# A change to a kernel

A Trainium2 kernel in Tile for eight cores. Each change is traced through the code before it is run; then its result is given, and at the end why.

## The inputs

From the reference program:

~~~python
kernel_name = 'mk_flamingo_gated_d1_seqx_r4_d19e44'
~~~

The reference program's inputs, by name, type and shape, before any split over the cores:

~~~text
x: bfloat16 [4, 512, 256]
ctx_768: bfloat16 [4, 1024, 192]
g_xattn: bfloat16 [1]
g_ffn: bfloat16 [1]
L0_xattn_Wq: bfloat16 [256, 256]
L0_xattn_bq: bfloat16 [256]
L0_xattn_Wk: bfloat16 [192, 256]
L0_xattn_bk: bfloat16 [256]
L0_xattn_Wv: bfloat16 [192, 256]
L0_xattn_bv: bfloat16 [256]
L0_xattn_Wo: bfloat16 [256, 256]
L0_xattn_bo: bfloat16 [256]
L0_ffn_norm_weight: bfloat16 [256]
L0_ffn_router_w: bfloat16 [8, 256]
L0_ffn_sw1: bfloat16 [256, 1024]
L0_ffn_sb1: bfloat16 [1024]
L0_ffn_sw2: bfloat16 [1024, 256]
L0_ffn_sb2: bfloat16 [256]
L0_ffn_ew1: bfloat16 [8, 256, 1024]
L0_ffn_eb1: bfloat16 [8, 1024]
L0_ffn_ew2: bfloat16 [8, 1024, 256]
L0_ffn_eb2: bfloat16 [8, 256]
~~~

## The kernel

This version passes the check below.

~~~python
import contextlib
import concourse.bass as bass
import concourse.tile as tile
from concourse import mybir
from concourse.masks import make_identity
BF = mybir.dt.bfloat16
F32 = mybir.dt.float32
I32 = mybir.dt.int32
U32 = mybir.dt.uint32
ACT = mybir.ActivationFunctionType
ALU = mybir.AluOpType
X = mybir.AxisListType.X
SCORE_LIMIT = 64.0
WHY = "the values are counts of at most 256 selected slots"
def input_shard_spec():
    return {
        "x": (("core_a", "core_b"), "hbm", None),
        "ctx_768": (("core_a", "core_b"), None, None),
    }
def kernel(tc, ins, outs):
    nc = tc.nc
    P = 128
    PE, AC, DV, PL = (mybir.EngineType.PE, mybir.EngineType.Activation, mybir.EngineType.DVE,
                      mybir.EngineType.Pool)
    V, A, G, T = nc.vector, nc.scalar, nc.gpsimd, nc.tensor
    with (
        tc.sbuf_pool(name="const", bufs=1) as cp,
        tc.sbuf_pool(name="wts", bufs=1) as wp,
        tc.sbuf_pool(name="work", bufs=1) as sb,
        tc.sbuf_pool(name="pp", bufs=6) as pp,
        tc.sbuf_pool(name="rot", bufs=3) as rot,
        tc.sbuf_pool(name="sl", bufs=1) as sl,
        tc.psum_pool(name="ps_s", bufs=2) as ps_s,
        tc.psum_pool(name="ps_o", bufs=1) as ps_o,
        tc.psum_pool(name="ps_h", bufs=2) as ps_h,
        tc.psum_pool(name="ps_m", bufs=1) as ps_m,
        tc.block(schedule_with_timeline_sim=True),
    ):
        x_sb = sb.tile([P, 2, 256], BF, name="x_sb")
        nc.sync.dma_start(out=x_sb[:], in_=ins["x"][0].rearrange("(t p) d -> p t d", p=P))
        ctx_sb = sb.tile([P, 8, 192], BF, name="ctx_sb")
        for n in range(2):
            nc.sync.dma_start(out=ctx_sb[:, 4 * n:4 * n + 4, :],
                              in_=ins["ctx_768"][0].rearrange("(p j) d -> p j d", j=8)[:, 4 * n:4 * n + 4, :])
        wk = cp.tile([96, 2, 256], BF, name="wk")
        nc.sync.dma_start(out=wk[:], in_=ins["L0_xattn_Wk"][:].rearrange("(k p) n -> p k n", p=96))
        brow0 = cp.tile([4, P], BF, name="brow0")
        nc.sync.dma_start(out=brow0[0:2, :], in_=ins["L0_xattn_bq"][:].rearrange("(r c) -> r c", c=P))
        nc.sync.dma_start(out=brow0[2:4, :], in_=ins["L0_xattn_bk"][:].rearrange("(r c) -> r c", c=P))
        wq = cp.tile([P, 2, 256], BF, name="wq")
        nc.sync.dma_start(out=wq[:], in_=ins["L0_xattn_Wq"][:].rearrange("(k p) n -> p k n", p=P))
        wv = cp.tile([96, 2, 256], BF, name="wv")
        nc.sync.dma_start(out=wv[:], in_=ins["L0_xattn_Wv"][:].rearrange("(k p) n -> p k n", p=96))
        gb = cp.tile([P, 2], BF, name="gb")
        nc.sync.dma_start(out=gb[:, 0:1], in_=ins["g_xattn"][:].partition_broadcast(P))
        nc.sync.dma_start(out=gb[:, 1:2], in_=ins["g_ffn"][:].partition_broadcast(P))
        brow = cp.tile([P, P], BF, name="brow")
        NB_SB1, NB_EB2, NB_BO, NB_BV, NB_SB2, NB_NW = 64, 72, 88, 90, 92, 94
        wo = cp.tile([P, 2, 280], BF, name="wo")
        rw8 = cp.tile([8, 256], BF, name="rw8")
        eb8 = cp.tile([8, 256], BF, name="eb8")
        nc.sync.dma_start(out=brow[NB_BO:NB_BO + 2, :], in_=ins["L0_xattn_bo"][:].rearrange("(r c) -> r c", c=P))
        nc.sync.dma_start(out=brow[NB_BV:NB_BV + 2, :], in_=ins["L0_xattn_bv"][:].rearrange("(r c) -> r c", c=P))
        nc.sync.dma_start(out=brow[NB_SB2:NB_SB2 + 2, :], in_=ins["L0_ffn_sb2"][:].rearrange("(r c) -> r c", c=P))
        nc.sync.dma_start(out=brow[NB_NW:NB_NW + 2, :],
                          in_=ins["L0_ffn_norm_weight"][:].rearrange("(r c) -> r c", c=P))
        nc.sync.dma_start(out=brow[0:64, :], in_=ins["L0_ffn_eb1"][:].rearrange("e (r c) -> (e r) c", c=P))
        nc.sync.dma_start(out=brow[64:72, :], in_=ins["L0_ffn_sb1"][:].rearrange("(r c) -> r c", c=P))
        nc.sync.dma_start(out=brow[72:88, :], in_=ins["L0_ffn_eb2"][:].rearrange("e (r c) -> (e r) c", c=P))
        nc.sync.dma_start(out=rw8[:], in_=ins["L0_ffn_router_w"][:, :])
        nc.sync.dma_start(out=eb8[:], in_=ins["L0_ffn_eb2"][:, :])
        nc.sync.dma_start(out=wo[:, :, 0:256], in_=ins["L0_xattn_Wo"][:].rearrange("(k p) n -> p k n", p=P))
        w1 = [wp.tile([P, 2, 1024], BF, name=f"w1_{e}") for e in range(9)]
        w2 = [wp.tile([P, 8, 256], BF, name=f"w2_{e}") for e in range(9)]
        nc.sync.dma_start(out=w1[8][:], in_=ins["L0_ffn_sw1"][:].rearrange("(k p) n -> p k n", p=P))
        nc.sync.dma_start(out=w2[8][:], in_=ins["L0_ffn_sw2"][:].rearrange("(k p) n -> p k n", p=P))
        for e in range(8):
            nc.sync.dma_start(out=w1[e][:], in_=ins["L0_ffn_ew1"][e].rearrange("(k p) n -> p k n", p=P))
            nc.sync.dma_start(out=w2[e][:], in_=ins["L0_ffn_ew2"][e].rearrange("(k p) n -> p k n", p=P))
        man0 = tc.manual_schedule(engines={PE, DV, PL})
        man0.__enter__()
        warm = sb.tile([P, 1], F32, name="warm")
        wz = cp.tile([P, 256], BF, name="wz")
        V.memset(wz[:], 0.0)
        V.memset(warm[:], 0.0)
        A.activation(warm[:], warm[:], ACT.Exp)
        V.memset(brow[96:P, :], 0.0)
        zl = cp.tile([P, 280], BF, name="zl")
        V.memset(zl[:], 0.0)
        mhalf = cp.tile([P, 1], F32, name="mhalf")
        G.memset(mhalf[:], -0.5)
        ident = cp.tile([P, P], BF, name="ident")
        make_identity(nc, ident[:])
        hm = cp.tile([P, 8], F32, name="hm")
        G.memset(hm[:], 1.0)
        G.affine_select(out=hm[:], in_=hm[:], compare_op=ALU.is_ge, fill=0.0, base=0,
                        pattern=[[-16, 8]], channel_multiplier=1)
        G.affine_select(out=hm[:], in_=hm[:], compare_op=ALU.is_ge, fill=0.0, base=15,
                        pattern=[[16, 8]], channel_multiplier=-1)
        iota8 = cp.tile([P, 8], F32, name="iota8")
        G.iota(iota8[:], pattern=[[1, 8]], base=0, channel_multiplier=0, allow_small_or_imprecise_dtypes=True)
        va = sb.tile([P, 8, 16, 17], BF, name="va")
        G.memset(va[:, :, :, 16:17], 1.0)
        wu_ps = ps_s.tile([P, 1024], F32, tag="S", name="wu_ps")
        for i in range(12):
            T.matmul(wu_ps[:, 0:256], lhsT=wz[:, 0:P], rhs=wz[:], start=True, stop=True)
        st = sb.tile([P, 2, 6], F32, name="st")
        mv = sb.tile([P, 2, 2], F32, name="mv")
        rstd = sb.tile([P, 2], F32, name="rstd")
        xh = sb.tile([P, 2, 256], BF, name="xh")
        def ln_stats(t):
            V.bn_stats(out=st[:, t, :], in_=x_sb[:, t, :])
            V.bn_aggr(out=mv[:, t, :], in_=st[:, t, :])
            V.tensor_scalar_add(out=rstd[:, t:t + 1], in0=mv[:, t, 1:2], scalar1=1e-5)
            G.tensor_tensor(out=rstd[:, t:t + 1], in0=rstd[:, t:t + 1], in1=mhalf[:], op=ALU.pow)
        def x_hat(t):
            V.tensor_scalar(out=xh[:, t, :], in0=x_sb[:, t, :], scalar1=mv[:, t, 0:1], scalar2=rstd[:, t:t + 1],
                            op0=ALU.subtract, op1=ALU.mult)
        ln_stats(0)
        x_hat(0)
        cT = sb.tile([96, 2, 1024], BF, name="cT")
        def c_tr(n, k):
            c_ps = (ps_h, ps_s)[n].tile([96, 512], BF, tag="hS"[n], name="c_ps")
            for j in range(4):
                T.transpose(c_ps[:, j * P:(j + 1) * P], ctx_sb[:, n * 4 + j, k * 96:(k + 1) * 96], ident[:])
            return c_ps
        def c_out(n, k, c_ps):
            (A.copy, V.tensor_copy)[k](out=cT[:, k, n * 512:(n + 1) * 512], in_=c_ps[:])
        kT = sb.tile([P, 2, 1024], BF, name="kT")
        qT = sb.tile([P, 2, 256], BF, name="qT")
        qz = sb.tile([P, 2, 16, P], BF, name="qz")
        bt = cp.tile([P, 4], F32, name="bt")
        def k_half(m, n, eng):
            k_ps = ps_h.tile([P, 512], F32, tag="h", name="k_ps")
            for k in range(2):
                T.matmul(k_ps[:], lhsT=wk[:, k, m * P:(m + 1) * P], rhs=cT[:, k, n * 512:(n + 1) * 512],
                         start=(k == 0), stop=(k == 1))
            if eng is A:
                A.activation(kT[:, m, n * 512:(n + 1) * 512], k_ps[:], ACT.Identity, bias=bt[:, 2 + m:3 + m])
            else:
                V.tensor_scalar_add(out=kT[:, m, n * 512:(n + 1) * 512], in0=k_ps[:], scalar1=bt[:, 2 + m:3 + m])
        xT = sb.tile([P, 2, 2, P], BF, name="xT")
        def x_tr(t):
            xT_ps = ps_m.tile([P, 2, P], BF, tag="m", name="xT_ps")
            for k in range(2):
                T.transpose(xT_ps[:, k, :], xh[:, t, k * P:(k + 1) * P], ident[:])
            V.tensor_copy(out=xT[:, t, :, :], in_=xT_ps[:])
        def q_proj(t, m):
            q_ps = ps_m.tile([P, P], F32, tag="m", name="q_ps")
            for k in range(2):
                T.matmul(q_ps[:], lhsT=wq[:, k, m * P:(m + 1) * P], rhs=xT[:, t, k, :], start=(k == 0), stop=(k == 1))
            V.tensor_scalar_add(out=qT[:, m, t * P:(t + 1) * P], in0=q_ps[:], scalar1=bt[:, m:m + 1])
        def q_mask(t, h, eng):
            eng.tensor_scalar_mul(out=qz[:, t, h, :], in0=qT[:, h // 8, t * P:(t + 1) * P],
                                  scalar1=hm[:, h % 8:h % 8 + 1])
        c00 = c_tr(0, 0)
        c_out(0, 0, c00)
        c01 = c_tr(0, 1)
        c_out(0, 1, c01)
        c10 = c_tr(1, 0)
        c_out(1, 0, c10)
        x_tr(0)
        c11 = c_tr(1, 1)
        bt_ps = ps_o.tile([P, 4], BF, tag="o", name="bt_ps")
        T.transpose(bt_ps[:], brow0[:], ident[0:4, 0:4])
        c_out(1, 1, c11)
        V.tensor_copy(out=bt[:], in_=bt_ps[:])
        k_half(0, 0, A)
        q_proj(0, 0)
        q_mask(0, 0, V)
        q_mask(0, 1, V)
        k_half(0, 1, A)
        iota_c = cp.tile([P, 256], BF, name="iota_c")
        G.iota(iota_c[:], pattern=[[1, 256]], base=0, channel_multiplier=0, allow_small_or_imprecise_dtypes=True)
        iota_b = cp.tile([P, P], BF, name="iota_b")
        G.iota(iota_b[:], pattern=[[1, P]], base=1, channel_multiplier=0, allow_small_or_imprecise_dtypes=True)
        tri = cp.tile([P, P], BF, name="tri")
        G.memset(tri[:], 1.0)
        G.affine_select(out=tri[:], in_=tri[:], compare_op=ALU.is_ge, fill=0.0, base=-1,
                        pattern=[[1, P]], channel_multiplier=-1)
        ones = cp.tile([P, P], BF, name="ones")
        last_const = G.memset(ones[:], 1.0)
        o_tiles = {}
        first_exp = []
        last_s = [None]
        def scores(t, h):
            m = h // 8
            s_ps = ps_s.tile([P, 8, P], F32, tag="S", name="s_ps")
            for j in range(8):
                last_s[0] = T.matmul(s_ps[:, j, :], lhsT=kT[:, m, j * P:(j + 1) * P], rhs=qz[:, t, h, :], start=True, stop=True)
            p_sb = pp.tile([P, 8, P], BF, tag="p", name="p_sb")
            first_exp.append(A.activation(p_sb[:], s_ps[:], ACT.Exp, scale=0.25))
            return p_sb
        zeroth = [scores(0, 0), scores(0, 1)]
        s_mark = last_s[0]
        ln_stats(1)
        man0.__exit__(None, None, None)
        for h in range(2, 8):
            q_mask(0, h, V)
        first_v = None
        def v_proj(g):
            nonlocal first_v
            with tc.issue_after(s_mark.ins):
                v_ps = ps_h.tile([P, 2, 256], F32, tag="h", name="v_ps")
                for j in range(2):
                    for k in range(2):
                        T.matmul(v_ps[:, j, :], lhsT=cT[:, k, (g * 2 + j) * P:(g * 2 + j + 1) * P], rhs=wv[:, k, :],
                                 start=(k == 0), stop=(k == 1))
            first_v = V.tensor_copy(out=va[:, g * 2:g * 2 + 2, :, 0:16], in_=v_ps[:].rearrange("p j (h d) -> p j h d", d=16))
        def av(t, h, p_sb):
            if h == 0:
                o_tiles[t] = (ps_o, ps_m)[t].tile([P, 280], F32, tag="om"[t], name="o_ps")
                T.matmul(o_tiles[t][:, 0:272], lhsT=zl[:, 0:P], rhs=zl[:, 0:272], start=True, stop=False,
                         skip_group_check=True)
            for j in range(8):
                T.matmul(o_tiles[t][:, h * 17:(h + 1) * 17], lhsT=p_sb[:, j, :], rhs=va[:, j, h, :], start=False,
                         stop=(h == 15 and j == 7), skip_group_check=True)
        at = sb.tile([P, 2, 256], BF, name="at")
        rl = sb.tile([P, 2, 16], F32, name="rl")
        aT = sb.tile([P, 2, 2, P], BF, name="aT")
        def norm_heads(t, half):
            ov = o_tiles[t][:, 0:272].rearrange("p (h d) -> p h d", d=17)[:, half * 8:half * 8 + 8, :]
            V.reciprocal(out=rl[:, t, half * 8:half * 8 + 8], in_=ov[:, :, 16])
            V.tensor_mul(out=at[:, t, half * P:(half + 1) * P].rearrange("p (h d) -> p h d", d=16),
                         in0=ov[:, :, 0:16],
                         in1=rl[:, t, half * 8:half * 8 + 8].unsqueeze(2).to_broadcast([P, 8, 16]))
        def select(t, half):
            V.copy_predicated(out=at[:, t, half * P:(half + 1) * P], mask=slow[:].to_broadcast([P, P]),
                              data=slow_at[:, t, half * P:(half + 1) * P])
        def attention(t, hooks, ps):
            for h in range(16):
                for f in hooks.get(h, ()):
                    f()
                if h + 2 < 16:
                    ps.append(scores(t, h + 2))
                if h >= 1:
                    with tc.issue_after(last_s[0].ins):
                        av(t, h - 1, ps[h - 1])
            av(t, 15, ps[15])
        def rest_q():
            k_half(1, 0, V)
            k_half(1, 1, V)
            q_proj(0, 1)
            for h in range(8, 16):
                q_mask(0, h, V)
            x_hat(1)
            x_tr(1)
            for m in range(2):
                q_proj(1, m)
            for h in range(16):
                q_mask(1, h, G)
        tg = cp.tile([P, 2], F32, name="tg")
        btf = cp.tile([P, 64], F32, name="btf")
        colb = cp.tile([P, 4], BF, name="colb")
        nwb = cp.tile([P, 2, 256], F32, name="nwb")
        rwf = cp.tile([8, 256], F32, name="rwf")
        r3 = cp.tile([8, 3, 256], BF, name="r3")
        rw3 = cp.tile([P, 2, 24], BF, name="rw3")
        woT = cp.tile([P, 2, 256], BF, name="woT")
        wrf = cp.tile([P, 2, 8], F32, name="wrf")
        xb = sb.tile([P, 2, 256], F32, name="xb")
        lb = sb.tile([P, 8], F32, name="lb")
        xrT = sb.tile([P, 2, 256], BF, name="xrT")
        lx = sb.tile([P, 3, 8], F32, name="lx")
        def weight_work():
            with tc.issue_after(first_exp[0].ins):
                A.activation(tg[:], gb[:], ACT.Exp, scale=2.0)
            V.tensor_scalar_add(out=tg[:], in0=tg[:], scalar1=1.0)
            V.reciprocal(out=tg[:], in_=tg[:])
            V.tensor_scalar(out=tg[:], in0=tg[:], scalar1=-2.0, scalar2=1.0, op0=ALU.mult, op1=ALU.add)
            xr_ps = ps_h.tile([P, 2, 2, P], BF, tag="h", name="xr_ps")
            for t in range(2):
                for k in range(2):
                    T.transpose(xr_ps[:, k, t, :], x_sb[:, t, k * P:(k + 1) * P], ident[:])
            V.tensor_copy(out=xrT[:], in_=xr_ps[:].rearrange("p k t c -> p k (t c)"))
            bc_ps = ps_h.tile([P, P], BF, tag="h", name="bc_ps")
            T.transpose(bc_ps[:], brow[:], ident[:])
            V.tensor_copy(out=btf[:], in_=bc_ps[:, 0:64])
            V.tensor_copy(out=colb[:], in_=bc_ps[:, NB_BO:NB_BO + 4])
            nw_ps = ps_h.tile([P, 4, P], F32, tag="h", name="nw_ps")
            for i, r in enumerate((NB_NW, NB_NW + 1, NB_SB2, NB_SB2 + 1)):
                T.matmul(nw_ps[:, i, :], lhsT=ident[:, r:r + 1].to_broadcast([P, P]), rhs=brow[:], start=True, stop=True)
            V.tensor_copy(out=nwb[:], in_=nw_ps[:].rearrange("p (a b) c -> p a (b c)", a=2))
            V.tensor_mul(out=rwf[:], in0=rw8[:], in1=nwb[0:8, 0, :])
            for i in range(3):
                V.tensor_copy(out=r3[:, i, :], in_=rwf[:])
                if i < 2:
                    V.tensor_sub(out=rwf[:], in0=rwf[:], in1=r3[:, i, :])
            r3_ps = ps_h.tile([P, 2, 3, 8], BF, tag="h", name="r3_ps")
            for k in range(2):
                for i in range(3):
                    T.transpose(r3_ps[:, k, i, :], r3[:, i, k * P:(k + 1) * P], ident[0:8, 0:8])
            V.tensor_copy(out=rw3[:], in_=r3_ps[:].rearrange("p k i e -> p k (i e)"))
            lx_ps = ps_h.tile([P, 3, 24], F32, tag="h", name="lx_ps")
            for i in range(3):
                for k in range(2):
                    T.matmul(lx_ps[:, i, :], lhsT=(xrT[:, k, i * P:(i + 1) * P] if i < 2 else ones[:]), rhs=rw3[:, k, :],
                             start=(k == 0), stop=(k == 1))
            V.reduce_sum(out=lx[:], in_=lx_ps[:].rearrange("p a (i e) -> p a e i", i=3), axis=X)
            wT_ps = ps_h.tile([P, 2, 2, P], BF, tag="h", name="wT_ps")
            for o in range(2):
                for k in range(2):
                    T.transpose(wT_ps[:, o, k, :], wo[:, k, o * P:(o + 1) * P], ident[:])
            V.tensor_copy(out=woT[:], in_=wT_ps[:].rearrange("p o k c -> p o (k c)"))
            wr_ps = ps_h.tile([P, 2, 24], F32, tag="h", name="wr_ps")
            for k in range(2):
                for o in range(2):
                    T.matmul(wr_ps[:, k, :], lhsT=woT[:, o, k * P:(k + 1) * P], rhs=rw3[:, o, :], start=(o == 0),
                             stop=(o == 1))
            V.reduce_sum(out=wrf[:], in_=wr_ps[:].rearrange("p k (i e) -> p k e i", i=3), axis=X)
            for i in range(3):
                V.tensor_copy(out=wo[:, :, 256 + 8 * i:264 + 8 * i], in_=wrf[:])
                if i < 2:
                    V.tensor_sub(out=wrf[:], in0=wrf[:], in1=wo[:, :, 256 + 8 * i:264 + 8 * i])
        def weight_late():
            be_ps = ps_h.tile([P, 280], F32, tag="h", name="be_ps")
            for k in range(2):
                T.matmul(be_ps[:], lhsT=colb[:, 2 + k:3 + k].to_broadcast([P, P]), rhs=wo[:, k, :], start=(k == 0), stop=False,
                         skip_group_check=True)
            for k in range(2):
                T.matmul(be_ps[:, 256:280], lhsT=colb[:, k:k + 1].to_broadcast([P, P]), rhs=rw3[:, k, :], start=False, stop=False,
                         skip_group_check=True)
                T.matmul(be_ps[:, k * P:(k + 1) * P], lhsT=ident[:, NB_BO + k:NB_BO + k + 1].to_broadcast([P, P]),
                         rhs=brow[:], start=False, stop=(k == 1), skip_group_check=True)
            for t in range(2):
                V.scalar_tensor_tensor(out=xb[:, t, :], in0=be_ps[:, 0:256], scalar=tg[:, 0:1], in1=x_sb[:, t, :],
                                       op0=ALU.mult, op1=ALU.add)
            V.reduce_sum(out=lb[:], in_=be_ps[:, 256:280].rearrange("p (i e) -> p e i", i=3), axis=X)
            for t in range(2):
                V.scalar_tensor_tensor(out=lx[:, t, :], in0=lb[:], scalar=tg[:, 0:1], in1=lx[:, t, :],
                                       op0=ALU.mult, op1=ALU.add)
        slow = sb.tile([P, 1], I32, name="slow")
        slow_at = sb.tile([P, 2, 256], BF, name="slow_at")
        with tc.issue_after(last_const.ins):
            G.memset(slow_at[:], 0.0)
        slow_v = []
        def guard():
            blk = cp.tile([P, 8, 16], BF, name="blk")
            with tc.issue_after(first_v.ins):
                V.tensor_copy(out=blk[:], in_=hm[:].unsqueeze(2).to_broadcast([P, 8, 16]))
            am = sb.tile([P, 2, 2], F32, name="am")
            V.tensor_reduce(out=am[:, 0, :], in_=kT[:], axis=X, op=ALU.max, apply_absolute_value=True)
            V.tensor_reduce(out=am[:, 1, :], in_=qT[:], axis=X, op=ALU.max, apply_absolute_value=True)
            ab = sb.tile([P, 2], BF, name="ab")
            V.tensor_mul(out=ab[:], in0=am[:, 0, :], in1=am[:, 1, :])
            bd_ps = ps_m.tile([P, 2], F32, tag="m", name="bd_ps")
            T.matmul(bd_ps[:], lhsT=blk[:].rearrange("p a b -> p (a b)"), rhs=ab[:], start=True, stop=True)
            ok = sb.tile([P, 2], BF, name="ok")
            V.tensor_scalar(out=ok[:], in0=bd_ps[:], scalar1=0.25, scalar2=SCORE_LIMIT, op0=ALU.mult, op1=ALU.is_le)
            ok_ps = ps_m.tile([P, 1], F32, tag="m", name="ok_ps")
            for m in range(2):
                T.matmul(ok_ps[:], lhsT=ones[:], rhs=ok[:, m:m + 1], start=(m == 0), stop=(m == 1))
            V.tensor_scalar(out=slow[:], in0=ok_ps[:], scalar1=255.5, scalar2=None, op0=ALU.is_lt)
            _, val = nc.values_load_multi_w_load_instructions(
                slow[0:1, 0:1], min_val=0, max_val=1, skip_runtime_bounds_check_because="the value is a comparison's result")
            slow_v.append(val[0])
        attention(0, {0: [lambda g=g: v_proj(g) for g in range(4)], 2: [rest_q], 3: [weight_work], 8: [guard]}, zeroth)
        x2 = sb.tile([P, 2, 256], F32, name="x2")
        xc = sb.tile([P, 2, 256], F32, name="xc")
        nb = sb.tile([P, 2, 256], BF, name="nb")
        nT = sb.tile([P, 2, 2, P], BF, name="nT")
        mm = sb.tile([P, 2, 2, 8], BF, name="mm")
        gm = sb.tile([P, 2, 2, 8], BF, name="gm")
        ci = sb.tile([P, 2, 2, 8], I32, name="ci")
        pk = sb.tile([P, 2, 8], F32, name="pk")
        pos = sb.tile([P, 2, 2], F32, name="pos")
        w12 = sb.tile([P, 2, 2], F32, name="w12")
        def sm(shape, dt, name, t):
            return sb.tile(shape, dt, name=f"{name}{t}")
        nb_op = {}
        def post(t, pool, tag, mpool, mtag):
            if t == 0:
                a_ps = pool.tile([P, P], BF, tag=tag, name="a_ps")
                T.transpose(a_ps[:], at[:, t, P:256], ident[:])
                V.tensor_copy(out=aT[:, t, 1, :], in_=a_ps[:])
            else:
                norm_heads(1, 1)
                select(1, 1)
                a_ps = pool.tile([P, 2, P], BF, tag=tag, name="a_ps")
                for k in range(2):
                    T.transpose(a_ps[:, k, :], at[:, t, k * P:(k + 1) * P], ident[:])
                V.tensor_copy(out=aT[:, t, :, :], in_=a_ps[:])
            yield
            y_ps = mpool.tile([P, 280], F32, tag=mtag, name="y_ps")
            for k in range(2):
                T.matmul(y_ps[:], lhsT=aT[:, t, k, :], rhs=wo[:, k, :], start=(k == 0), stop=(k == 1))
            V.scalar_tensor_tensor(out=x2[:, t, :], in0=y_ps[:, 0:256], scalar=tg[:, 0:1], in1=xb[:, t, :],
                                   op0=ALU.mult, op1=ALU.add)
            st2 = sm([P, 6], F32, "st2", t)
            mv2 = sm([P, 2], F32, "mv2", t)
            lg = sm([P, 8], F32, "lg", t)
            V.bn_stats(out=st2[:], in_=x2[:, t, :])
            V.reduce_sum(out=lg[:], in_=y_ps[:, 256:280].rearrange("p (i e) -> p e i", i=3), axis=X)
            V.bn_aggr(out=mv2[:], in_=st2[:])
            V.scalar_tensor_tensor(out=lg[:], in0=lg[:], scalar=tg[:, 0:1], in1=lx[:, t, :], op0=ALU.mult, op1=ALU.add)
            V.scalar_tensor_tensor(out=lg[:], in0=lx[:, 2, :], scalar=mv2[:, 0:1], in1=lg[:], op0=ALU.mult,
                                   op1=ALU.subtract, reverse1=True)
            u2 = sm([P, 1], F32, "u2", t)
            r2 = sm([P, 1], F32, "r2", t)
            V.tensor_scalar(out=u2[:], in0=mv2[:, 1:2], scalar1=1e-5, scalar2=1e-8, op0=ALU.add, op1=ALU.mult)
            mx = sm([P, 8], F32, "mx", t)
            ix = sm([P, 8], U32, "ix", t)
            V.max(out=mx[:], in_=lg[:])
            V.tensor_add(out=u2[:], in0=u2[:], in1=mv2[:, 1:2])
            G.tensor_tensor(out=r2[:], in0=u2[:], in1=mhalf[:], op=ALU.pow)
            V.max_index(out=ix[:], in_max=mx[:], in_values=lg[:])
            i8 = iota8[:].unsqueeze(1).to_broadcast([P, 2, 8])
            ib = ix[:, 0:2].unsqueeze(2).to_broadcast([P, 2, 8])
            V.tensor_tensor(out=mm[:, t, :, :], in0=i8, in1=ib, op=ALU.is_equal)
            V.tensor_tensor(out=gm[:, t, :, :], in0=i8, in1=ib, op=ALU.is_gt)
            mk = sm([P, 8], F32, "mk", t)
            mko = V.tensor_add(out=mk[:], in0=mm[:, t, 0, :], in1=mm[:, t, 1, :])
            with tc.issue_after(mko.ins):
                V.scalar_tensor_tensor(out=xc[:, t, :], in0=x2[:, t, :], scalar=mv2[:, 0:1], in1=nwb[:, 0, :],
                                       op0=ALU.subtract, op1=ALU.mult)
            yield
            r_ps = pool.tile([P, 3, 8], F32, tag=tag, name="r_ps")
            for i, (l, r) in enumerate(((ones, mm), (tri, mm), (ones, gm))):
                for k in range(2):
                    T.matmul(r_ps[:, i, :], lhsT=l[:], rhs=r[:, t, k, :], start=(k == 0), stop=(k == 1))
            V.tensor_scalar_max(out=ci[0:1, t, 0, :], in0=r_ps[0:1, 0, :], scalar1=1.0)
            V.scalar_tensor_tensor(out=pk[:, t, :], in0=r_ps[:, 1, :], scalar=1.0, in1=mk[:], op0=ALU.add, op1=ALU.mult)
            V.tensor_copy(out=ci[0:1, t, 1, :], in_=r_ps[0:1, 2, :])
            rk = sm([P, 3, 8], F32, "rk", t)
            V.tensor_copy(out=rk[:], in_=r_ps[:])
            nb_op[t] = V.tensor_scalar_mul(out=nb[:, t, :], in0=xc[:, t, :], scalar1=r2[:])
            yield
            n_ps = pool.tile([P, 2, P], BF, tag=tag, name="n_ps")
            for k in range(2):
                T.transpose(n_ps[:, k, :], nb[:, t, k * P:(k + 1) * P], ident[:])
            if t == 1:
                A.copy(out=nT[:, t, :, :], in_=n_ps[:])
            else:
                V.tensor_copy(out=nT[:, t, :, :], in_=n_ps[:])
            tmp = sm([P, 2, 8], F32, "tmp", t)
            V.tensor_add(out=rk[:, 0, :], in0=rk[:, 1, :], in1=rk[:, 2, :])
            V.tensor_mul(out=tmp[:], in0=mm[:, t, :, :], in1=rk[:, 0, :].unsqueeze(1).to_broadcast([P, 2, 8]))
            V.reduce_sum(out=pos[:, t, :], in_=tmp[:], axis=X)
            w = w12[:, t, :]
            nr = sm([P, 1], F32, "nr", t)
            V.tensor_scalar_mul(out=nr[:], in0=r2[:], scalar1=-1.0)
            A.activation(w, mx[:, 0:2], ACT.Exp, scale=nr[:])
            V.tensor_scalar_add(out=w, in0=w, scalar1=1.0)
            V.reciprocal(out=w, in_=w)
            V.scalar_tensor_tensor(out=nr[:], in0=w12[:, t, 0:1], scalar=1e-6, in1=w12[:, t, 1:2], op0=ALU.add,
                                   op1=ALU.add)
            V.reciprocal(out=nr[:], in_=nr[:])
            V.tensor_scalar_mul(out=w, in0=w, scalar1=nr[:])
        x2b = sb.tile([P, 2, 256], F32, name="x2b")
        mine = [sb.tile([P, 256], BF, name=f"mine{t}") for t in range(2)]
        every = [sb.tile([P, 8, 256], BF, name=f"every{t}") for t in range(2)]
        Ge = sb.tile([P, 2, 8, P], BF, name="Ge")
        Xe = sb.tile([P, 2, 8, 2, P], BF, name="Xe")
        eoS = [sb.tile([P, 8, 2, P], BF, name=f"eoS{t}") for t in range(2)]
        for t in range(2):
            with tc.issue_after(last_const.ins):
                G.memset(eoS[t][:], 0.0)
        eoT = [sb.tile([P, 2, 384], BF, name=f"eoT{t}") for t in range(2)]
        GT = sb.tile([P, 2, 2, P], BF, name="GT")
        wdT = sb.tile([8, 2, P], BF, name="wdT")
        eo = sb.tile([P, 2, 2, 256], BF, name="eo")
        hS = sb.tile([P, 2, 8, P], BF, name="hS")
        def bias_mm(out, r, n=P):
            T.matmul(out, lhsT=brow[:], rhs=ident[:, r:r + 1].to_broadcast([P, n]), start=True, stop=False)
        def shared_l1(t, g, ev):
            h_ps = ps_h.tile([P, 4, P], F32, tag="h", name="h_ps")
            for jj in range(4):
                j = g * 4 + jj
                bias_mm(h_ps[:, jj, :], NB_SB1 + j)
                for k in range(2):
                    T.matmul(h_ps[:, jj, :], lhsT=w1[8][:, k, j * P:(j + 1) * P], rhs=nT[:, t, k, :],
                             start=False, stop=(k == 1))
            if ev is A:
                A.activation(hS[:, t, g * 4:g * 4 + 4, :], h_ps[:], ACT.Relu)
            else:
                V.tensor_scalar_max(out=hS[:, t, g * 4:g * 4 + 4, :], in0=h_ps[:], scalar1=0.0)
        def shared_l2(t):
            y_ps = (ps_o, ps_m)[t].tile([P, 256], F32, tag="om"[t], name="ysh_ps")
            for j in range(8):
                T.matmul(y_ps[:], lhsT=hS[:, t, j, :], rhs=w2[8][:, j, :], start=(j == 0), stop=(j == 7))
            with tc.issue_after(nb_op[1].ins) if t == 1 else contextlib.nullcontext():
                V.scalar_tensor_tensor(out=x2b[:, t, :], in0=nwb[:, 1, :], scalar=tg[:, 1:2], in1=x2[:, t, :],
                                       op0=ALU.mult, op1=ALU.add)
            V.scalar_tensor_tensor(out=x2b[:, t, :], in0=y_ps[:], scalar=tg[:, 1:2], in1=x2b[:, t, :],
                                   op0=ALU.mult, op1=ALU.add)
        def gather(t, evs, e2s=range(4)):
            for e2 in e2s:
                x_ps = ps_h.tile([P, 2, 2, P], F32, tag="h", name="x_ps")
                for i in range(2):
                    e = 2 * e2 + i
                    V.tensor_scalar(out=Ge[:, t, e, :], in0=iota_b[:], scalar1=pk[:, t, e:e + 1], scalar2=None,
                                    op0=ALU.is_equal)
                    for k in range(2):
                        T.matmul(x_ps[:, i, k, :], lhsT=nb[:, t, k * P:(k + 1) * P], rhs=Ge[:, t, e, :], start=True,
                                 stop=True)
                if evs[e2 % 2] is A:
                    A.copy(out=Xe[:, t, 2 * e2:2 * e2 + 2, :, :], in_=x_ps[:])
                else:
                    V.tensor_copy(out=Xe[:, t, 2 * e2:2 * e2 + 2, :, :], in_=x_ps[:])
        regs = {}
        def load_counts(t):
            _, cnt = nc.values_load_multi_w_load_instructions(
                ci[0:1, t, 0, :], engines=[PE, DV, AC], min_val=1, max_val=P,
                skip_runtime_bounds_check_because=WHY)
            _, offs = nc.values_load_multi_w_load_instructions(
                ci[0:1, t, 1, :], engines=[PL, DV], min_val=0, max_val=256,
                skip_runtime_bounds_check_because=WHY)
            r = {"off": offs}
            for name, eng, base, step in (("pe_r", T, 0, []), ("pe_b", T, 8, None), ("dv_2", V, 0, [(P, 2)]),
                                          ("dv_4", V, 8, [(P, 4)]), ("ac_1", A, 0, []), ("ac_4", A, 8, [(P, 4)])):
                r[name] = [eng.shape_register(16 * t + base + e) for e in range(8)]
                for g in range(2):
                    es = range(4 * g, 4 * g + 4)
                    eng.move_shape([r[name][e] for e in es],
                                   [[(0, cnt[e])] if step is None else [(1, cnt[e])] + step for e in es])
            regs[t] = r
        def bias_dyn(t, out, r, e):
            T.matmul(out.shape_from_register(regs[t]["pe_r"][e]), lhsT=brow[:],
                     rhs=ident[:, r:r + 1].to_broadcast([P, P]).shape_from_register(regs[t]["pe_b"][e]),
                     start=True, stop=False)
        hid = {}
        def expert_l1(t, e, ev, col=False):
            r = regs[t]
            n = r["pe_r"][e]
            h = hid[t, e] = rot.tile([P, 8, P], BF, tag=f"hR{t}", name="hR")
            h_ps = ps_s.tile([P, 8, P], F32, tag="S", name="h_ps")
            for j in range(8):
                if j >= 4 or not col:
                    bias_dyn(t, h_ps[:, j, :], e * 8 + j, e)
                for k in range(2):
                    T.matmul(h_ps[:, j, :].shape_from_register(n), lhsT=w1[e][:, k, j * P:(j + 1) * P],
                             rhs=Xe[:, t, e, k, :].shape_from_register(n), start=(j < 4 and col and k == 0), stop=(k == 1))
            if ev is not A:
                V.tensor_scalar_max(out=h[:, 4:8, :].shape_from_register(r["dv_4"][e]),
                                    in0=h_ps[:, 4:8, :].shape_from_register(r["dv_4"][e]), scalar1=0.0)
            if not col:
                A.activation(h[:, 0:4, :].shape_from_register(r["ac_4"][e]),
                             h_ps[:, 0:4, :].shape_from_register(r["ac_4"][e]), ACT.Relu)
            for j in range(4 if col else 0):
                A.activation(h[:, j, :].shape_from_register(r["ac_1"][e]),
                             h_ps[:, j, :].shape_from_register(r["ac_1"][e]), ACT.Relu,
                             bias=btf[:, e * 8 + j:e * 8 + j + 1])
            if ev is A:
                A.activation(h[:, 4:8, :].shape_from_register(r["ac_4"][e]),
                             h_ps[:, 4:8, :].shape_from_register(r["ac_4"][e]), ACT.Relu)
        def expert_l2(t, e, copy):
            r = regs[t]
            n = r["pe_r"][e]
            h = hid[t, e]
            if e % 2:
                eo_ps = ps_o.tile([P, 2, P], F32, tag="o", name="eo_ps")
            else:
                eo_ps = ps_m.tile([P, 2, P], F32, tag="m", name="eo_ps")
            for oh in range(2):
                for j in range(8):
                    T.matmul(eo_ps[:, oh, :].shape_from_register(n), lhsT=w2[e][:, j, oh * P:(oh + 1) * P],
                             rhs=h[:, j, :].shape_from_register(n), start=(j == 0), stop=(j == 7))
            V.tensor_copy(out=eoS[t][:, e, :, :].shape_from_register(r["dv_2"][e]),
                          in_=eo_ps[:].shape_from_register(r["dv_2"][e]))
            copy.tensor_copy(out=eoT[t][:, :, bass.ds(r["off"][e], P)], in_=eoS[t][:, e, :, :])
        def combine_w(t):
            g12 = sm([P, 2, 256], BF, "g12", t)
            for i in range(2):
                V.tensor_scalar(out=g12[:, i, :], in0=iota_c[:], scalar1=pos[:, t, i:i + 1],
                                scalar2=w12[:, t, i:i + 1], op0=ALU.is_equal, op1=ALU.mult)
            wd = sm([P, 2, 8], BF, "wd", t)
            V.tensor_mul(out=wd[:], in0=mm[:, t, :, :], in1=w12[:, t, :].unsqueeze(2).to_broadcast([P, 2, 8]))
            gt_ps = ps_h.tile([P, 3, P], F32, tag="h", name="gt_ps")
            for i in range(2):
                T.matmul(gt_ps[0:8, 2, :], lhsT=wd[:, i, :], rhs=ident[:], start=(i == 0), stop=(i == 1))
            for c in range(2):
                for i in range(2):
                    T.matmul(gt_ps[:, c, :], lhsT=g12[:, i, c * P:(c + 1) * P], rhs=ident[:], start=(i == 0),
                             stop=(i == 1))
            V.tensor_copy(out=GT[:, t, :, :], in_=gt_ps[:, 0:2, :])
            V.tensor_copy(out=wdT[:, t, :], in_=gt_ps[0:8, 2, :])
        def combine_t(t):
            et_ps = ps_h.tile([P, 2, 256], BF, tag="h", name="et_ps")
            for c in range(2):
                for oh in range(2):
                    T.transpose(et_ps[:, c, oh * P:(oh + 1) * P], eoT[t][:, oh, c * P:(c + 1) * P], ident[:])
            V.tensor_copy(out=eo[:, t, :, :], in_=et_ps[:])
        def combine_y(t):
            y_ps = ps_m.tile([P, 256], F32, tag="m", name="yr_ps")
            T.matmul(y_ps[:], lhsT=wdT[:, t, :], rhs=eb8[:], start=True, stop=False)
            for c in range(2):
                T.matmul(y_ps[:], lhsT=GT[:, t, c, :], rhs=eo[:, t, c, :], start=False, stop=(c == 1))
            V.scalar_tensor_tensor(out=mine[t][:], in0=y_ps[:], scalar=tg[:, 1:2], in1=x2b[:, t, :],
                                   op0=ALU.mult, op1=ALU.add)
        ov = outs[0].rearrange("b (hf t p) d -> p (b hf) t d", hf=2, t=2, p=P)
        def exchange(t):
            with tc.collective(replica_groups=[list(range(8))], shared_outs=[every[t][:]], sems=1) as cc:
                (recv,) = cc.sems
                cc.remote_dma_broadcast_einops(every[t][:], mine[t][:], remote_sem=recv, repeat="R p f -> S p R f")
                cc.wait_inc(recv, 16, acquire=[every[t][:]])
            for i, eng in enumerate((nc.sync, nc.scalar if t == 1 else nc.sync)):
                eng.dma_start(out=ov[:, 4 * i:4 * i + 4, t], in_=every[t][:, 4 * i:4 * i + 4, :])
        def tr_half0(t, pool, tag):
            a_ps = pool.tile([P, P], BF, tag=tag, name="a_ps")
            T.transpose(a_ps[:], at[:, t, 0:P], ident[:])
            V.tensor_copy(out=aT[:, t, 0, :], in_=a_ps[:])
        first = [scores(1, 0), scores(1, 1)]
        with tc.issue_after(last_s[0].ins):
            weight_late()
        with tc.If(slow_v[0] != 0):
            for t in range(2):
                for m in range(2):
                    with tc.For_i(0, 8, 1) as hh:
                        f_ps = ps_s.tile([P, 1024], F32, tag="S", name="f_ps")
                        for n in range(2):
                            T.matmul(f_ps[:, n * 512:(n + 1) * 512],
                                     lhsT=qz[:, t, bass.ds(hh + m * 8, 1), :].rearrange("p a b -> p (a b)"),
                                     rhs=kT[:, m, n * 512:(n + 1) * 512], start=True, stop=True)
                        f_sc = sl.tile([P, 1024], F32, name="f_sc")
                        f_mx = sl.tile([P, 1], F32, name="f_mx")
                        f_l = sl.tile([P, 1], F32, name="f_l")
                        V.tensor_scalar(out=f_sc[:], in0=f_ps[:], scalar1=0.25, scalar2=-10000.0, op0=ALU.mult,
                                        op1=ALU.max)
                        V.tensor_scalar_min(out=f_sc[:], in0=f_sc[:], scalar1=10000.0)
                        V.reduce_max(out=f_mx[:], in_=f_sc[:], axis=X)
                        V.tensor_scalar_mul(out=f_mx[:], in0=f_mx[:], scalar1=-1.0)
                        f_p = sl.tile([P, 8, P], BF, name="f_p")
                        A.activation(f_p[:].rearrange("p a b -> p (a b)"), f_sc[:], ACT.Exp, bias=f_mx[:],
                                     accum_out=f_l[:])
                        f_t = ps_h.tile([P, 8, P], BF, tag="h", name="f_t")
                        for j in range(8):
                            T.transpose(f_t[:, j, :], f_p[:, j, :], ident[:])
                        f_pt = sl.tile([P, 8, P], BF, name="f_pt")
                        V.tensor_copy(out=f_pt[:], in_=f_t[:])
                        f_o = ps_m.tile([P, 16], F32, tag="m", name="f_o")
                        for j in range(8):
                            T.matmul(f_o[:], lhsT=f_pt[:, j, :],
                                     rhs=va[:, j, bass.ds(hh + m * 8, 1), 0:16].rearrange("p a b -> p (a b)"),
                                     start=(j == 0), stop=(j == 7))
                        V.reciprocal(out=f_l[:], in_=f_l[:])
                        V.tensor_scalar_mul(out=slow_at[:, t, bass.ds((hh + m * 8) * 16, 16)], in0=f_o[:],
                                            scalar1=f_l[:])
        norm_heads(0, 0)
        select(0, 0)
        norm_heads(0, 1)
        select(0, 1)
        tr_half0(0, ps_h, "h")
        attention(1, {2: [lambda: list(post(0, ps_h, "h", ps_o, "o"))], 13: [lambda: norm_heads(1, 0), lambda: select(1, 0)]}, first)
        gather(0, (V, V))
        with tc.manual_schedule(engines={PE, AC}):
            load_counts(0)
            p1 = post(1, ps_h, "h", ps_o, "o")
            next(p1)
            expert_l1(0, 0, A)
            next(p1)
            expert_l1(0, 1, A)
            expert_l2(0, 0, G)
            expert_l1(0, 2, A)
            expert_l2(0, 1, G)
            shared_l1(0, 0, A)
            shared_l1(0, 1, A)
            next(p1)
            expert_l2(0, 2, G)
            expert_l1(0, 3, A)
            shared_l2(0)
            expert_l1(0, 4, A)
            expert_l2(0, 3, G)
            list(p1)
            expert_l1(0, 5, A)
            expert_l2(0, 4, G)
            gather(1, (A, V), (0, 1))
            expert_l1(0, 6, V)
            expert_l2(0, 5, G)
            gather(1, (A, V), (2, 3))
            expert_l1(0, 7, V)
            expert_l2(0, 6, G)
            shared_l1(1, 0, A)
            shared_l1(1, 1, V)
            load_counts(1)
            expert_l1(1, 0, V)
            expert_l2(0, 7, V)
            shared_l2(1)
            combine_w(0)
            expert_l1(1, 1, V)
            combine_t(0)
            expert_l2(1, 0, G)
            expert_l1(1, 2, V)
            combine_y(0)
            expert_l2(1, 1, G)
            for e in range(3, 8):
                expert_l1(1, e, V)
                expert_l2(1, e - 1, G)
                if e == 4:
                    combine_w(1)
            expert_l2(1, 7, V)
            combine_t(1)
            combine_y(1)
        exchange(0)
        exchange(1)
~~~

## The check

Each version is built for the chip and then run in the instruction-level simulator with its race detector on. The run must end, and the outputs must be finite and agree with the reference within bounds. A version can fail by a data race, a semaphore race, a deadlock, NaN or inf, wrong values, a read of memory that it has not written, or a refusal by the build. The simulator fills memory that was never written with NaN and refuses most reads of bytes that still belong to an earlier tile. Tile gives a tile its slot at its first write; tiles of one tag take their slots in the order in which the code first writes them, while other ready work may be reordered; a deadlock over slots is found when the kernel is built.

## Change 1, to the kernel above

~~~diff
--- before.py
+++ after.py
@@ -250,7 +250,7 @@
             for h in range(16):
                 q_mask(1, h, G)
         tg = cp.tile([P, 2], F32, name="tg")
-        btf = cp.tile([P, 64], F32, name="btf")
+        btf = cp.tile([P, 72], F32, name="btf")
         colb = cp.tile([P, 4], BF, name="colb")
         nwb = cp.tile([P, 2, 256], F32, name="nwb")
         rwf = cp.tile([8, 256], F32, name="rwf")
@@ -275,7 +275,7 @@
             V.tensor_copy(out=xrT[:], in_=xr_ps[:].rearrange("p k t c -> p k (t c)"))
             bc_ps = ps_h.tile([P, P], BF, tag="h", name="bc_ps")
             T.transpose(bc_ps[:], brow[:], ident[:])
-            V.tensor_copy(out=btf[:], in_=bc_ps[:, 0:64])
+            V.tensor_copy(out=btf[:], in_=bc_ps[:, 0:72])
             V.tensor_copy(out=colb[:], in_=bc_ps[:, NB_BO:NB_BO + 4])
             nw_ps = ps_h.tile([P, 4, P], F32, tag="h", name="nw_ps")
             for i, r in enumerate((NB_NW, NB_NW + 1, NB_SB2, NB_SB2 + 1)):
@@ -460,20 +460,21 @@
         wdT = sb.tile([8, 2, P], BF, name="wdT")
         eo = sb.tile([P, 2, 2, 256], BF, name="eo")
         hS = sb.tile([P, 2, 8, P], BF, name="hS")
-        def bias_mm(out, r, n=P):
-            T.matmul(out, lhsT=brow[:], rhs=ident[:, r:r + 1].to_broadcast([P, n]), start=True, stop=False)
         def shared_l1(t, g, ev):
             h_ps = ps_h.tile([P, 4, P], F32, tag="h", name="h_ps")
             for jj in range(4):
                 j = g * 4 + jj
-                bias_mm(h_ps[:, jj, :], NB_SB1 + j)
                 for k in range(2):
                     T.matmul(h_ps[:, jj, :], lhsT=w1[8][:, k, j * P:(j + 1) * P], rhs=nT[:, t, k, :],
-                             start=False, stop=(k == 1))
-            if ev is A:
-                A.activation(hS[:, t, g * 4:g * 4 + 4, :], h_ps[:], ACT.Relu)
-            else:
-                V.tensor_scalar_max(out=hS[:, t, g * 4:g * 4 + 4, :], in0=h_ps[:], scalar1=0.0)
+                             start=(k == 0), stop=(k == 1))
+            for jj in range(4):
+                j = g * 4 + jj
+                b = btf[:, NB_SB1 + j:NB_SB1 + j + 1]
+                if ev is A:
+                    A.activation(hS[:, t, j, :], h_ps[:, jj, :], ACT.Relu, bias=b)
+                else:
+                    V.tensor_scalar(out=hS[:, t, j, :], in0=h_ps[:, jj, :], scalar1=b, scalar2=0.0, op0=ALU.add,
+                                    op1=ALU.max)
         def shared_l2(t):
             y_ps = (ps_o, ps_m)[t].tile([P, 256], F32, tag="om"[t], name="ysh_ps")
             for j in range(8):
@@ -498,6 +499,22 @@
                 else:
                     V.tensor_copy(out=Xe[:, t, 2 * e2:2 * e2 + 2, :, :], in_=x_ps[:])
         regs = {}
+        def gather_dyn(t):
+            r = regs[t]
+            for e2 in range(4):
+                x_ps = ps_h.tile([P, 2, 2, P], F32, tag="h", name="x_ps")
+                for i in range(2):
+                    e = 2 * e2 + i
+                    n = r["pe_r"][e]
+                    V.tensor_scalar(out=Ge[:, t, e, :], in0=iota_b[:], scalar1=pk[:, t, e:e + 1], scalar2=None,
+                                    op0=ALU.is_equal)
+                    for k in range(2):
+                        T.matmul(x_ps[:, i, k, :].shape_from_register(n), lhsT=nb[:, t, k * P:(k + 1) * P],
+                                 rhs=Ge[:, t, e, :].shape_from_register(n), start=True, stop=True)
+                for i in range(2):
+                    e = 2 * e2 + i
+                    V.tensor_copy(out=Xe[:, t, e, :, :].shape_from_register(r["dv_2"][e]),
+                                  in_=x_ps[:, i, :, :].shape_from_register(r["dv_2"][e]))
         def load_counts(t):
             _, cnt = nc.values_load_multi_w_load_instructions(
                 ci[0:1, t, 0, :], engines=[PE, DV, AC], min_val=1, max_val=P,
@@ -646,47 +663,52 @@
             load_counts(0)
             p1 = post(1, ps_h, "h", ps_o, "o")
             next(p1)
-            expert_l1(0, 0, A)
+            expert_l1(0, 0, A, True)
             next(p1)
-            expert_l1(0, 1, A)
+            expert_l1(0, 1, A, True)
             expert_l2(0, 0, G)
-            expert_l1(0, 2, A)
+            expert_l1(0, 2, A, True)
             expert_l2(0, 1, G)
             shared_l1(0, 0, A)
+            next(p1)
+            expert_l1(0, 3, V, True)
+            expert_l2(0, 2, G)
+            list(p1)
+            load_counts(1)
             shared_l1(0, 1, A)
-            next(p1)
-            expert_l2(0, 2, G)
-            expert_l1(0, 3, A)
+            expert_l1(0, 4, V, True)
+            expert_l2(0, 3, G)
+            gather_dyn(1)
             shared_l2(0)
-            expert_l1(0, 4, A)
-            expert_l2(0, 3, G)
-            list(p1)
-            expert_l1(0, 5, A)
+            expert_l1(0, 5, V, True)
             expert_l2(0, 4, G)
-            gather(1, (A, V), (0, 1))
-            expert_l1(0, 6, V)
+            expert_l1(0, 6, V, True)
             expert_l2(0, 5, G)
-            gather(1, (A, V), (2, 3))
-            expert_l1(0, 7, V)
+            shared_l1(1, 0, A)
+            expert_l1(0, 7, V, True)
             expert_l2(0, 6, G)
-            shared_l1(1, 0, A)
             shared_l1(1, 1, V)
-            load_counts(1)
-            expert_l1(1, 0, V)
+            expert_l1(1, 0, V, True)
             expert_l2(0, 7, V)
+            combine_w(0)
+            expert_l1(1, 1, V, True)
             shared_l2(1)
-            combine_w(0)
-            expert_l1(1, 1, V)
+            expert_l2(1, 0, G)
             combine_t(0)
-            expert_l2(1, 0, G)
-            expert_l1(1, 2, V)
+            expert_l1(1, 2, V, True)
+            expert_l2(1, 1, G)
             combine_y(0)
-            expert_l2(1, 1, G)
-            for e in range(3, 8):
-                expert_l1(1, e, V)
-                expert_l2(1, e - 1, G)
-                if e == 4:
-                    combine_w(1)
+            expert_l1(1, 3, V, True)
+            expert_l2(1, 2, G)
+            combine_w(1)
+            expert_l1(1, 4, V, True)
+            expert_l2(1, 3, G)
+            expert_l1(1, 5, V, True)
+            expert_l2(1, 4, G)
+            expert_l1(1, 6, V, True)
+            expert_l2(1, 5, G)
+            expert_l1(1, 7, V)
+            expert_l2(1, 6, G)
             expert_l2(1, 7, V)
             combine_t(1)
             combine_y(1)
~~~

### Trace

1. Hunks in order.
 - `btf` grows from [P, 64] to [P, 72] F32, 32 bytes more per partition.
 - Its copy now takes `bc_ps[:, 0:72]`.
 - `bias_mm` goes. `shared_l1` opens its groups with `start=(k == 0)`, and evacuates `h_ps` (tag "h") in four pieces with a bias column from `btf`.
 - New `gather_dyn(t)`: tag "h", `Ge`, `Xe`, shape registers `pe_r` and `dv_2`.
 - The schedule: `expert_l1` runs with `col=True` except (1, 7); `load_counts(1)` moves up to just after `list(p1)`; `gather(1, ...)` becomes `gather_dyn(1)`; the shared and combine calls move. Tags touched: S, h, o, m, hR0, hR1.

2. Who writes `btf[:, 64:72]`? `T.transpose(bc_ps[:], brow[:], ident[:])` gives `bc_ps[p, r] = brow[r, p]` for all 128 columns. Rows 64..71 are loaded by `brow[64:72, :]` from `L0_ffn_sb1`, and NB_SB1 is 64. For j=0 the column is 64, for j=7 it is 71, inside 72. The write sits in `weight_work`, at h=3 of `attention(0)`, long before `shared_l1`.

3. Does the new bias equal the removed one? The old matmul gave `out[m, n] = sum_p brow[p, m] * ident[p, r] = brow[r, m]`. The new one adds `btf[m, r] = brow[r, m]`, per output partition. Relu follows in both: by ACT as func(in + bias), by V as `op0=ALU.add, op1=ALU.max` with 0.0. The values are equal up to fp32 rounding. `bias_mm` had no other caller; `bias_dyn` has its own matmul.

4. Accumulation in `shared_l1`: jj=0 has k=0 with start and k=1 with stop, then jj=1 likewise. The four groups share one 2 KiB bank, and each start clears bits over the whole bank. Is an open group damaged? No: each group closes before the next starts, and the Trainium skill's PSUM page says that only bits are cleared, not data. All four reads come after all eight matmuls in the code, and Tile serialises same-bank accesses of two engines within a tile, so the jj=0 read waits for the jj=3 write too. One engine does all four reads. The V form takes one PSUM tensor, one [P, 1] F32 pointer and an immediate; the output is bf16 in SBUF. That is legal. `hS[:, t, 0..7]` is filled completely by g=0 and g=1.

5. `gather_dyn(1)`: are the register shapes right? In `load_counts`, `pe_r` has step `[]`, hence `[(1, cnt)]`; `pe_b` has None, hence step 0. `dv_2` is `[(1, cnt), (128, 2)]`. `x_ps[:, i, k, :]` is written in columns 0..cnt-1 for k=0 and 1. The copy reads `x_ps[:, i, :, :]` with (1, cnt) and (128, 2): the k stride in `x_ps` is 128 elements, and in `Xe[:, t, e, :, :]` it is 128 too. The read set equals the write set. The (128, 2) form is the one that `eo_ps` to `eoS` uses, with the same strides.

6. Does anything read the rest of `Xe[:, 1]`, now never written? Only `expert_l1` reads it, with `Xe[:, t, e, k, :].shape_from_register(n)`, n = `pe_r`: columns 0..cnt-1. With an empty expert, `tensor_scalar_max(..., scalar1=1.0)` makes cnt 1; column 0 of `Ge` is then zero and column 0 of `x_ps` is written. `Ge` itself is written in all 128 columns. No unwritten byte is reached for e=0, e=4 or e=7. For t=0 the full `gather(0, (V, V))` remains.

7. Are the t=1 shape registers set before their use? `load_counts(1)` comes before `gather_dyn(1)` in the schedule, two experts later. Indices are `16 * t + base + e`: t=0 uses 0..15, t=1 uses 16..31, so no live t=0 shape is overwritten although experts 4..7 of t=0 still run. `regs` holds separate dicts.

8. Is `ci[0:1, 1, ...]` written before the moved load? `p1` yields three times. The first two `next(p1)` do the transpose of `at`, then y and routing; the third does `r_ps`, both `ci` writes and `nb`; `list(p1)` does `n_ps`, `nT` and `w12`. `load_counts(1)` comes after `list(p1)`. PE and ACT wait there for V, whose inputs come from earlier PE work. No cycle.

9. More registers at once? On Pool, offsets of t=0 for e=3..6 are still wanted when the eight of t=1 load, about 12 or 13 instead of 8. On DV only `off[7]` of t=0 is used, beside the t=1 counts and offsets. The Trainium skill does not give a register count; this stays a small open risk.

10. `col=True` in `expert_l1`. j=0..3: no bias matmul, start at k=0, stop at k=1. j=4..7: `bias_dyn` with start, then two adds. `h_ps` is 4 KiB, two banks: j 0..3 in one, 4..7 in the other. ACT reads columns 0..3 one by one with `ac_1` = `[(1, cnt)]` and bias `btf[:, e*8+j]`; for e=7, j=3 that is column 59. `brow` row e*8+j is that same bias by the `(e r) c` load. With `ev` V, the vector engine reads the other bank; with A, ACT does it with `ac_4`. Every `h[:, j, 0:cnt]` is written, which is what `expert_l2` reads.

11. Slots. The hR0 order is l1 0, l1 1, l2 0, l1 2, l2 1, l1 3, l2 2, l1 4, l2 3, and so on to l1 7, l2 6, l2 7: two live of three buffers. hR1 starts l1(1,0), l1(1,1), l2(1,0) and ends l1 7, l2 6, l2 7: two as well. Does a PSUM tile stay open across a later one of its tag? The `p1` stages each finish the reads of their tile before the yield; `x_ps`, `h_ps`, `ysh_ps`, `eo_ps`, `gt_ps`, `et_ps`, `yr_ps` are all read within their own call. PE and ACT follow code order, and every tile's readers precede the next claimant in code. No wait points forward.

12. Data order of the moved calls. `shared_l1(0, 1)` precedes `shared_l2(0)`, with `expert_l1(0, 4)`, `expert_l2(0, 3)` and `gather_dyn(1)` between. `shared_l1(1, 0)` and `(1, 1)` precede `shared_l2(1)`, and follow `list(p1)`, which writes `nT[:, 1]`. `combine_t(0)` follows `expert_l2(0, 7, V)`; `combine_y(0)` follows `combine_w(0)`, `combine_t(0)` and `shared_l2(0)`. `combine_w(1)` needs `pos` and `w12` from `list(p1)`. `combine_y(1)` is last.

13. The overlapping `eoT` writes of 128 columns at `off[e]` need ascending e. `expert_l2` is still called 0..7 for each t, on G until the last on V, and the tiles `eoT[0]` and `eoT[1]` are separate. The last write of e ends at or beyond column 256, so all columns read by `combine_t` are covered.

14. Weighing: no step found a fault. The riskiest new access is the `dv_2` copy from a partly written `x_ps` into `Xe`. It is closed by the matmuls writing exactly `shape_from_register(n)` columns and by `expert_l1` reading through the same count. What remains open is the register pressure of step 9 and the first use of the `ac_1` activation. The forecast is a pass.

Verdict before the run: it passes the check (chance of passing: 85 in 100).

### Result

The version passed the check.

## Why change 1 passed

A near version read memory that it had not written, or went out of bounds:

~~~text
concourse.bass_interp.WorkerFailure: Worker process crashed during simulation: 1 (exit code 1), 2 (exit code 1), 3 (exit code 1), 4 (exit code 1), 5 (exit code 1), 6 (exit code 1), 7 (exit code 1), 8 (exit code 1)
Worker 1 raised RuntimeError: Attempt to read data for sbuf tensor Ge_804 (id: 110) accessed memory that's uninitialized
(The other workers' errors are in this exception's `raised`, and on stderr.)
~~~

From that version to this one:

~~~diff
--- before.py
+++ after.py
@@ -507,4 +507,6 @@
                     e = 2 * e2 + i
                     n = r["pe_r"][e]
+                    V.tensor_scalar(out=Ge[:, t, e, :], in0=iota_b[:], scalar1=pk[:, t, e:e + 1], scalar2=None,
+                                    op0=ALU.is_equal)
                     for k in range(2):
                         T.matmul(x_ps[:, i, k, :].shape_from_register(n), lhsT=nb[:, t, k * P:(k + 1) * P],
~~~

The place most easily broken is `gather_dyn(1)`, which replaces `gather(1, ...)`. The old helper wrote `Ge[:, t, e, :]` itself before each pair of matmuls, so dropping it also drops the only writer of `Ge[:, 1, ...]`; `gather(0, (V, V))` fills the t=0 half alone. In the passing version `gather_dyn` writes all 128 columns by `V.tensor_scalar(out=Ge[:, t, e, :], in0=iota_b[:], ...)`, and the matmul then reads `rhs=Ge[:, t, e, :].shape_from_register(n)`.

The near version differs by just those two lines, and worker 1 stopped with `Attempt to read data for sbuf tensor Ge_804 ... uninitialized`. The reader is the matmul in `gather_dyn(1)`: the only other line that reads `Ge` is the matmul in `gather`, which now runs for t=0 alone and after its own writes.

The register shapes hold as well: the matmuls write `(1, cnt)` columns of `x_ps` for both k, the `dv_2` copy reads `(1, cnt), (128, 2)`, and `expert_l1` reads `Xe` through the same count. `scalar1=1.0` in the `ci` write keeps cnt at least 1.

The rule that decides is the check's refusal of never-written memory, confirmed by the message.

On a chip. No chip run of this version is shown, and a pass in the simulator leaves that open.

The trace in hindsight. The forecast was right, and step 6 decided it: "`Ge` itself is written in all 128 columns" is the line whose absence failed the near version, and the step's cnt = 1 case closes the empty expert. Steps 2, 5 and 10 recount correctly: bias columns 64 to 71 inside 72, strides of 128 on both sides, column 59 for e=7, j=3.

Step 13's "The last write of e ends at or beyond column 256" holds: `off[7]` is 256 less the count of expert 7, which is at most 128, one for each token, as `max_val=P` declares; offsets reach at most 256, so the write also stays inside the 384 columns of `eoT`.

The pass settles step 9's register doubt, which rested on an unprinted limit, and step 14's doubt about `ac_1`, for this build and the simulator.

To carry over. When a helper is replaced by a register-shaped one, check that every buffer the old helper wrote, here `Ge` for t=1, still has a writer covering all that the new reads reach.
